# A change to a kernel

A Trainium2 kernel in raw Bass. Each change is traced through the code before it is run; then its result is given, and at the end why.

## The inputs

The reference program's inputs, by name, type and shape:

~~~text
L0_attn_hidden_states: float32 [8, 256, 256]
L0_attn_Wq: float32 [2048, 256]
L0_attn_Wk: float32 [2048, 256]
L0_attn_Wv: float32 [4096, 256]
L0_attn_Wo: float32 [256, 4096]
L0_attn_Wq_conv: float32 [2048, 128, 4]
L0_attn_bq_conv: float32 [2048]
L0_attn_Wk_conv: float32 [2048, 128, 4]
L0_attn_bk_conv: float32 [2048]
L0_attn_Wg: float32 [16, 256]
L0_attn_bg: float32 [16]
L0_attn_Wb: float32 [16, 256]
L0_attn_bb: float32 [16]
L0_ffn_gate_w: float32 [256, 7]
L0_ffn_expert_bias: float32 [7]
L0_ffn_shared_w1: float32 [1, 256, 256]
L0_ffn_shared_w2: float32 [1, 128, 256]
L0_ffn_routed_w1: float32 [7, 256, 256]
L0_ffn_routed_w2: float32 [7, 128, 256]
L1_attn_w_qkv: float32 [768, 256]
L1_attn_w_swiglu: float32 [2048, 256]
L1_attn_w_out: float32 [256, 1024]
L1_ffn_gate_w: float32 [8, 256]
L1_ffn_w1: float32 [8, 176, 256]
L1_ffn_w2: float32 [8, 176, 256]
L1_ffn_w3: float32 [8, 256, 176]
L1_ffn_sw1: float32 [352, 256]
L1_ffn_sw2: float32 [352, 256]
L1_ffn_sw3: float32 [256, 352]
L2_attn_wq: float32 [256, 256]
L2_attn_bq: float32 [256]
L2_attn_wk: float32 [256, 256]
L2_attn_bk: float32 [256]
L2_attn_wv: float32 [256, 256]
L2_attn_bv: float32 [256]
L2_attn_wo: float32 [256, 256]
L2_attn_bo: float32 [256]
L2_ffn_Wsh_up: float32 [2, 256, 128]
L2_ffn_Wsh_down: float32 [2, 128, 256]
L2_ffn_Wrt_up: float32 [16, 256, 128]
L2_ffn_Wrt_down: float32 [16, 128, 256]
L2_ffn_W_router: float32 [256, 16]
L3_attn_Wq: float32 [16, 256]
L3_attn_Wk: float32 [16, 256]
L3_attn_Wog: float32 [256, 256]
L3_attn_Wig: float32 [256, 256]
L3_attn_g_weight: float32 [256]
L3_ffn_W_router: float32 [8, 256]
L3_ffn_W_sgate: float32 [1, 256]
L3_ffn_Ws_gate_up: float32 [256, 1408]
L3_ffn_Ws_down: float32 [704, 256]
L3_ffn_We_gate_up: float32 [8, 256, 352]
L3_ffn_We_down: float32 [8, 176, 256]
~~~

## The kernel

This version passes the check below. Parts that the changes do not touch are left out, as marked.

~~~python
import concourse.bass as bass
from concourse import mybir
from contextlib import ExitStack
F32 = mybir.dt.float32
F32R = mybir.dt.float32r
BF16 = mybir.dt.bfloat16
I32 = mybir.dt.int32
F16 = mybir.dt.float16
ACT = mybir.ActivationFunctionType
ALU = mybir.AluOpType
AX = mybir.AxisListType
P = 128
# ... lines 13 to 16 left out
W = 512
# ... lines 18 to 29 left out
PIECES = 4
# ... lines 31 to 35 left out
PAIR_COL = HEAD_COLS
# ... lines 37 to 55 left out
class Layer:
    def __init__(self, J, act, scale):
        self.J, self.act, self.scale = J, act, scale
        self.cols = 2 * KC * P + D
class Sparse:
    def __init__(self, E, F, J, pre, act, gated, router):
        self.E, self.F, self.J, self.pre, self.act, self.gated, self.router = E, F, J, pre, act, gated, router
        self.ups = 2 if gated else 1
        self.cols = self.ups * KC * P + D
        self.HC = 2 if F > P else 1
        self.hid = F // self.HC
        self.piece = 608 if gated else 512
        self.per = 2 if gated else 1
        self.ecols = self.piece * self.per
        self.base = J * self.cols
        self.width = self.base + E * self.ecols
        self.pieces = J + E * self.per
        self.blocks = (2 * T + E * (P - 1)) // P
        self.steps = NW * J
        self.early = pre * J
        self.late = self.steps - self.early
        self.slots = self.paced()
    def added_in(self, w):
        return max(0, (w + 1) * self.J - self.early)
    def front_of(self, g):
        return max(self.slot_of(GROUP * g + GROUP - 1), self.late + g)
    def slot_of(self, t):
        return self.slots[t]
    def paced(self):
        slots, k = [], 2
        for t in range(NT):
            added = self.added_in(t // (W // P))
            k = max(k, added + 1 if added else 0)
            if slots.count(k) == (1 + k % 2 if k < self.late else 2):
                k += 1
            slots.append(k)
        return slots
class Stage:
    def __init__(self, kind, name, before, tailed):
        self.kind, self.name = kind, name
        self.f = FFNS[name] if kind == 'ffn' else None
        self.m = MOES[name] if kind == 'moe' else None
        self.tailed, self.next = tailed, None
        self.routed = kind == 'moe' or name == 'L0'
        self.router = self.m.router if self.m else 0
        (self.pieces, self.steps, self.ln, self.tr, self.l0, self.moe, self.rt, self.added, self.blocks, self.xd, self.gates) = before
FFNS = {
    'L0': Layer(J=L0_E + 1, act=ACT.Silu, scale=0.5),
    'AFT': Layer(J=L1_DFF // P, act=ACT.Silu, scale=1.0),
}
MOES = {
    'L1': Sparse(E=L1_E, F=L1_I, J=3, pre=2, act=ACT.Silu, gated=True, router=1),
    'L2': Sparse(E=L2_E, F=L2_F, J=L2_SH, pre=3, act=ACT.Gelu, gated=False, router=2),
    'L3': Sparse(E=L3_E, F=L3_I, J=6, pre=2, act=ACT.Silu, gated=True, router=3),
}
FFNW = max(_f.J * _f.cols for _f in FFNS.values())
EXPERTS = NW * L0_E
EARLY_UPS = 2 * len(SHIFTS) + NW
RAW_SLOTS, RAW_COLS = 4, 768
MOEW = max(_m.width for _m in MOES.values())
MAXB = max(_m.blocks for _m in MOES.values())
NBP = 48
# ... lines 118 to 123 stand in the diff
def build(nc, d, out):
    with ExitStack() as ctx:
        def size_of(shape, dt):
            n = 2 if dt in (BF16, F16) else 4
            for s in shape[1:]:
                n *= s
            return -(-n // 64) * 64
        class Region:
            def __init__(self, lo, hi):
                self.hi, self.at = hi, lo
            def put(self, name, shape, dt=F32):
                t = nc.alloc_sbuf_tensor_at(name, shape, dt, offset=self.at)
                self.at += size_of(shape, dt)
                assert self.at <= self.hi, (name, self.at - self.hi)
                return t
        main = Region(-(-nc.sbuf_base // 64) * 64, nc.sbuf_usable_end)
        X = main.put('X', [P, NT, D])
        XTH = main.put('XTH', [P, KC, T], F32R)
        xtl = main.at
        XTL = main.put('XTL', [P, KC, T], F32R)
        RAW = main.put('RAW', [P, RAW_SLOTS, RAW_COLS])
        IDZ = main.put('IDZ', [P, S])
        TAB = main.put('TAB', [P, 2, P])
        ID, BLK, ONE = TAB[:, 0, :], TAB[0:112, 1, 0:112], TAB[0:112, 1, 112:113]
        ONE16 = main.put('ONE16', [P, 16])
        CSH = main.put('CSH', [112, len(SHIFTS)], I32)
        RWS = main.put('RWS', [P, 4, KC, 64], F32R)
        HALVES = main.put('HALVES', [32, 16])
        SEVEN = main.put('SEVEN', [P, 2 * NT], I32)
        SIZES = main.put('SIZES', [P, 8])
        EB = main.put('EB', [P, 8])
        ORD = main.put('ORD', [P, 16])
        ST6 = main.put('ST6', [P, NT, 6])
        MV = main.put('MV', [P, NT, 2])
        VE = main.put('VE', [P, 2 * NT])
        SD = main.put('SD', [P, 2 * NT])
        NB = main.put('NB', [P, NT])
        RS = main.put('RS', [P, 2 * NT])
        TRB = main.put('TRB', [P, 2, P], BF16)
        IOH = main.put('IOH', [P, P], F16)
        IDH = main.put('IDH', [P, NT], F16)
        M128 = main.put('M128', [P, NT])
        RST = main.put('RST', [P, 16, NT])
        W12 = main.put('W12', [P, 2, NT])
        SGT = main.put('SGT', [P, NT])
        POSI = main.put('POSI', [P, 2 * NT], I32)
        IDX = main.put('IDX', [P, NBP], I32)
        EBI = main.put('EBI', [1, NBP], I32)
        xn0 = main.at
        XN = main.put('XN', [P, NT, D])
        a0, a1 = main.at, nc.sbuf_usable_end
        r = Region(a0, a1)
        WH = r.put('WH', [P, FFNW], F32R)
        WL = r.put('WL', [P, FFNW], F32R)
        HID = r.put('HID', [P, L0_E, T])
        sc0 = r.at
# ... lines 180 to 207 left out
        SGS = r.put('SGS', [P, 2, W])
        SHH = r.put('SHH', [P, 2, W], F32R)
        SHL = r.put('SHL', [P, 2, W], F32R)
# ... lines 211 to 255 left out
        HWH = r.put('HWH', [P, 2, ALL_COLS], F32R)
        HWL = r.put('HWL', [P, 2, ALL_COLS], F32R)
# ... lines 258 to 368 left out
        hh_done, h_ready, down_done = sem('hh_done'), sem('h_ready'), sem('down_done')
# ... lines 370 to 397 left out
        pieces = steps = ln = tr = l0 = moe = rt = added = blocks = xd = gates = 0
        for s in STAGES:
            kind, _, name = s.partition(':')
            tailed = len(stages) and stages[-1].kind == 'moe' and kind in ('moe', 'attn1', 'attn2')
            st = Stage(kind, name, (pieces, steps, ln, tr, l0, moe, rt, added, blocks, xd, gates), tailed)
            if tailed:
                stages[-1].next = st
            if kind == 'ffn':
                pieces += st.f.J
                steps += NW * st.f.J
# ... lines 408 to 410 left out
            if kind == 'moe':
                pieces += st.m.pieces
                steps += st.m.steps
                gates += st.m.steps * st.m.gated
# ... lines 415 to 422 left out
            if kind == 'attn0':
                pieces += (HK + 1) * PIECES
                xd += HK * NW
            if kind == 'attn1':
                pieces += KC
                tr += 1
            if kind == 'attn2':
                pieces += 4
                xd += B
            if kind == 'attn3':
                pieces += 10
# ... lines 434 to 442 left out
        def f32(ap):
            return ap.bitcast(F32)
# ... lines 445 to 449 left out
        def xt(k, lo, n):
            return XTH[:, k, bass.ds(lo, n)], XTL[:, k, bass.ds(lo, n)]
# ... lines 452 to 456 left out
        def rows_of(st, t):
            return XNR[:, t % GROUP, :] if st.tailed else XN[:, t, :]
        def banks_of(st):
            return TURN_BANKS if st.routed else RING
        def tables_vector(dve):
# ... lines 462 to 477 left out
            nc.vector.tensor_tensor(RWS[:, :, :, 16:32], RWR[:, :, :, :], f32(RWS[:, :, :, 0:16]), ALU.subtract).then_inc(consts, 1)
        def twice(a):
            return a[:, :].rearrange('p (m t) -> p m t', m=2)
        def front_moments(dve, st, g):
            tiles, part = tiles_of(g)
            if st.tailed:
# ... lines 484 to 511 left out
        def front_norm(act, st, g):
            act.wait_ge(ln_rs, GROUPS * st.ln + g + 1)
            if st.tailed and g:
# ... lines 515 to 520 left out
        def front_store(act, st, g):
            act.wait_ge(xn_ready, st.ln * NT + GROUP * (g + 1))
            rows = XNR[:, :, :] if st.tailed else XN[:, tiles_of(g)[1], :]
            nc.scalar.dma_start(dxn[g * W:(g + 1) * W, :].rearrange('(t p) d -> p t d', p=P), rows).then_inc(xn_out, 16)
        def front_turn(pe, st, p):
# ... lines 526 to 529 left out
            turn_pair(bank[banks[p % len(banks)]], XNR if st.tailed else XN, p, GROUP if st.tailed else NT)
# ... lines 531 to 593 left out
        def pair_low(dve, o, n, p):
            dve.wait_ge(xt_hi, n * HALF + p + 1)
            part = slice(p * 2 * P, (p + 1) * 2 * P)
            nc.vector.tensor_tensor(XTL[:, :, part], o[:, :].rearrange('p (k t) -> p k t', k=KC), f32(XTH[:, :, part]),
                                    ALU.subtract).then_inc(xt_lo, 1)
# ... lines 599 to 610 left out
        def best_two(lo, hi, E):
            n = hi - lo
            le, rk, cb = LE[:, lo:hi, 0:E], RK[:, lo:hi, 0:E], CB[:, lo:hi, 0:E]
            most = SM[:, 2, lo:hi]
# ... lines 615 to 655 left out
        def route0_vector(dve, st):
# ... lines 657 to 663 left out
            step(nc.vector.tensor_scalar(rk, rk, 1.0, None, ALU.subtract))
# ... lines 665 to 677 left out
        def search0_least(dve, st, n):
            dve.wait_ge(nflags, len(SHIFTS) * st.l0 + n + 1)
            step(nc.vector.tensor_scalar(NF[:, :], bank[4][0:112, 0:1], 1.0, 1.0, ALU.max, ALU.subtract))
# ... lines 681 to 691 left out
        def keep0_weights(dve, st, product):
# ... lines 693 to 700 left out
            step(nc.vector.tensor_tensor(flat(KEPT), flat(KEPT), total(1), ALU.subtract))
# ... lines 702 to 710 left out
        def up_tensor(pe, st, j, a, tok):
            ff = st.f
            pe.wait_ge(w_ready, st.pieces + j + 1)
            for m in range(2):
                for k in range(KC):
                    col = j * ff.cols + (m * KC + k) * P
                    last = mm3(bank[2 * m + a][:, :], (WH[:, col:col + P], WL[:, col:col + P]), xt(k, tok, W), k == 0, k == KC - 1)
            return last
        def down_tensor(st, j, a, first, final, low=6):
            col = j * st.f.cols + st.f.cols - D
# ... lines 721 to 726 left out
        def round_tensor(pe, st, i):
            ff = st.f
            before = at(nc.tensor, i, ff.J, st.steps)
            for j in range(ff.J):
                up_tensor(pe, st, j, j % 2, at(nc.tensor, i, W, 0)).then_inc(up_done, 1)
                if j:
                    pe.wait_ge(h_ready, before + j)
# ... lines 734 to 736 left out
        def last_down(pe, st, count):
            pe.wait_ge(h_ready, count)
            down_tensor(st, st.f.J - 1, (st.f.J - 1) % 2, False, True)
        def round_scalar(act, st, i):
            ff = st.f
            before = at(nc.scalar, i, ff.J, st.steps)
            for j in range(ff.J):
# ... lines 744 to 748 left out
                nc.scalar.activation(HH[:, j % 2, :], HF[:, j % 2, :], ACT.Copy).then_inc(hh_done, 1)
        def round_vector(dve, st, i):
            ff = st.f
            before = at(nc.vector, i, ff.J, st.steps)
            for j in range(ff.J):
# ... lines 754 to 761 left out
                dve.wait_ge(hh_done, before + (j + 1))
                nc.vector.tensor_tensor(HL[:, LOW_SLOT[a], :], HF[:, a, :], f32(HH[:, a, :]), ALU.subtract).then_inc(h_ready, 1)
        def add_result(st, tile, low=6):
# ... lines 765 to 773 left out
        def aft_tensor(pe, st):
            pe.wait_ge(xt_lo, st.tr * HALF)
            rounds(pe, round_tensor, st)
            last_down(pe, st, st.steps + NW * st.f.J)
        def aft_vector(dve, st):
            rounds(dve, round_vector, st)
            dve.wait_ge(down_done, st.steps + NW * st.f.J)
# ... lines 781 to 785 left out
        def l0_tensor(pe, st):
            front_tensor(pe, st)
            def up(s):
                w, j = (s, 0) if s < NW else expert_of(s - NW)
                if s >= 2:
                    pe.wait_ge(h_done, st.steps + s - 1)
                up_tensor(pe, st, j, s % 2, w * W).then_inc(up_done, 1)
            def shared_out(w):
                pe.wait_ge(h_ready, st.steps + w + 1)
# ... lines 795 to 797 left out
            def down(i):
# ... lines 799 to 805 left out
                pe.wait_ge(h_ready, st.steps + NW + i + 1)
# ... lines 807 to 828 left out
        def l0_scalar(act, st):
            front_scalar(act, st)
            route0_scalar(act, st)
            def silu(s):
                act.wait_ge(up_done, st.steps + s + 1)
                nc.scalar.activation(GS[:, s % 2, :], bank[s % 2][:, :], ACT.Silu).then_inc(act_done, 1)
            def shared_high(w):
                if w >= 2:
                    act.wait_ge(down_done, st.steps + w - 1)
                act.wait_ge(h_done, st.steps + w + 1)
                nc.scalar.activation(HH[:, w % 2, :], HF[:, w % 2, :], ACT.Copy).then_inc(hh_done, 1)
            def high(i):
                w, j = expert_of(i)
                act.wait_ge(down_done, st.steps + NW + max(i - 2, 0))
                act.wait_ge(h_done, st.steps + NW + i + 1)
                nc.scalar.activation(HH[:, i % 3, :], HID[:, j - 1, w * W:(w + 1) * W], ACT.Copy).then_inc(hh_done, 1)
# ... lines 845 to 867 left out
        def l0_pool(pool, st):
            for i in range(EXPERTS):
                w, j = expert_of(i)
                pool.wait_ge(h_ready, st.steps + NW + i)
                pool.wait_ge(down_done, st.steps + NW + max(i - 2, 0))
                pool.wait_ge(hh_done, st.steps + NW + i + 1)
                nc.gpsimd.tensor_tensor(HL[:, LOW_SLOT[i % 3], :], HID[:, j - 1, w * W:(w + 1) * W], f32(HH[:, i % 3, :]),
                                        ALU.subtract).then_inc(h_ready, 1)
        def l0_vector(dve, st):
            front_vector(dve, st)
            route0_vector(dve, st)
            def product(s):
                w, j = (s, 0) if s < NW else expert_of(s - NW)
                o = HID[:, j - 1, w * W:(w + 1) * W] if j else HF[:, s % 2, :]
                dve.wait_ge(act_done, st.steps + s + 1)
                nc.vector.tensor_tensor(o, GS[:, s % 2, :], bank[2 + s % 2][:, :], ALU.mult).then_inc(h_done, 1)
            def shared_low(w):
                if w >= 2:
                    dve.wait_ge(down_done, st.steps + w - 1)
                dve.wait_ge(hh_done, st.steps + w + 1)
                nc.vector.tensor_tensor(HL[:, LOW_SLOT[w % 2], :], HF[:, w % 2, :], f32(HH[:, w % 2, :]), ALU.subtract).then_inc(h_ready, 1)
            def shared_in(w):
                dve.wait_ge(down_done, st.steps + w + 1)
                add_result(st, w * (W // P)).then_inc(shared_done, 1)
            def added(i):
                w, j = expert_of(i)
                dve.wait_ge(down_done, st.steps + NW + i + 1)
# ... lines 895 to 905 left out
            shared_low(0)
            scores0_kept(dve, st, 1, 1)
            shared_low(1)
            for n in range(SEARCH):
# ... lines 910 to 916 left out
                if 1 <= n < 3:
                    shared_low(n + 1)
# ... lines 919 to 959 left out
        def shared_up(pe, st, s):
            m = st.m
            w, j = divmod(s, m.J)
            if w == 0:
                pe.wait_ge(w_ready, st.pieces + j + 1)
            for u in range(m.ups):
                for k in range(KC):
                    col = j * m.cols + (u * KC + k) * P
# ... lines 968 to 970 left out
        def shared_down(pe, st, s):
            m = st.m
            w, j = divmod(s, m.J)
            col = j * m.cols + m.cols - D
            pe.wait_ge(h_ready, st.steps + s + 1)
            if j == 0 and st.added + w:
                pe.wait_ge(shared_added, st.added + w)
            for u in range(W // P):
                hid = slice(u * P, (u + 1) * P)
                last = mm3(bank[6 + u // 2][:, (u % 2) * D:(u % 2 + 1) * D],
                           (SHH[:, s % 2, hid], SHL[:, s % 2, hid]), (MWH[:, col:col + D], MWL[:, col:col + D]),
# ... lines 982 to 996 left out
        def moe_tensor(pe, st):
            m = st.m
            F2 = m.ups * m.F
            if not st.tailed:
                front_tensor(pe, st)
            for s in range(m.early):
# ... lines 1003 to 1013 left out
            if m.early == 6:
                moe_inverse(pe, st, 2)
            shared_down(pe, st, m.early - 1)
            if m.early == 6:
# ... lines 1018 to 1059 left out
            pe.wait_ge(w_ready, st.pieces + m.pieces)
            cols = []
            for b in range(m.blocks + 3 * LAGS):
                if b < m.blocks:
                    if b % CHUNK == 0:
                        cols += expert_columns(m, b)
                    turn(b)
                if LAGS <= b < m.blocks + LAGS:
                    up(b - LAGS, cols[b - LAGS])
                if 2 * LAGS <= b < m.blocks + 2 * LAGS:
                    turn_hidden(b - 2 * LAGS)
                if 3 * LAGS <= b:
                    down(b - 3 * LAGS, cols[b - 3 * LAGS])
            nx = st.next
            for k in range(m.front_of(GROUPS - 1) + (5 if nx else 1)):
# ... lines 1075 to 1086 left out
                if k < m.late:
                    shared_up(pe, st, m.early + k)
                if 1 <= k <= m.late:
                    shared_down(pe, st, m.early + k - 1)
# ... lines 1091 to 1096 left out
        def shared_scalar(act, st, s):
            a = s % 2
            act.wait_ge(up_done, st.steps + s + 1)
            nc.scalar.activation(SGS[:, a, :], bank[a][:, :], st.m.act).then_inc(act_done, 1)
            if st.m.gated:
                act.wait_ge(h_done, st.gates + s + 1)
            else:
                act.wait_ge(act_done, st.steps + s + 1)
            nc.scalar.activation(SHH[:, a, :], SGS[:, a, :], ACT.Copy).then_inc(hh_done, 1)
        def piece_of(m, j):
            return (j * m.cols, m.cols) if j < m.J else (m.base + (j - m.J) * m.piece, m.piece)
        def pieces_by(m, s):
            return m.pieces if s == m.early else max(min(m.J, 4), -(-m.pieces * s // m.early))
        def pieces_high(act, st, lo, hi):
            for j in range(lo, hi):
                n = st.pieces + j
                at_, cols = piece_of(st.m, j)
                act.wait_ge(raw_in[n % RAW_SLOTS], 16 * (n // RAW_SLOTS + 1))
                nc.scalar.activation(MWH[:, at_:at_ + cols], RAW[:, n % RAW_SLOTS, 0:cols], ACT.Copy).then_inc(w_hi, 1)
        def moe_scalar(act, st):
            m = st.m
            if not st.tailed:
                front_scalar(act, st)
            if st.tailed:
# ... lines 1121 to 1128 left out
            for s in range(m.early):
                shared_scalar(act, st, s)
                if st.tailed:
                    pieces_high(act, st, pieces_by(m, s), pieces_by(m, s + 1))
# ... lines 1133 to 1158 left out
            for k in range(m.front_of(GROUPS - 1) + (4 if nx else 1)):
                if k < m.late:
                    shared_scalar(act, st, m.early + k)
# ... lines 1162 to 1187 left out
        def moe_shift(dve, st):
# ... lines 1189 to 1192 left out
            nc.vector.tensor_tensor(ML1[:, :, 0:E], lg, MS[:, 0, :].unsqueeze(2).to_broadcast([P, NT, E]), ALU.subtract).then_inc(routed, 1)
# ... lines 1194 to 1196 left out
            dve.wait_ge(r_exp, st.moe + 1)
            step(nc.vector.tensor_reduce(MS[:, 1, :], me, AX.X, ALU.add))
            step(nc.vector.reciprocal(MS[:, 1, :], MS[:, 1, :]))
            step(nc.vector.scalar_tensor_tensor(me, me, 0.5, MS[:, 1, :].unsqueeze(2).to_broadcast([P, NT, E]), ALU.mult, ALU.mult))
            moe_best(st, 0)
        def moe_second(dve, st):
            E = st.m.E
            step(nc.vector.scalar_tensor_tensor(MT[:, :, 0:E], MM[:, 0, :, 0:E], -4.0, ME[:, :, 0:E], ALU.mult, ALU.add))
            moe_best(st, 1)
            nc.vector.tensor_tensor(MB[:, 0:E, :].rearrange('p e t -> p t e'), MM[:, 0, :, 0:E], MM[:, 1, :, 0:E], ALU.add).then_inc(routed, 1)
        def moe_places(dve, st):
            E = st.m.E
            flat = lambda t: t[:, 0:E, :].rearrange('p e t -> p (e t)')
            before, totals = slots_of(st, 0, E), slots_of(st, 1, E)
            dve.wait_ge(r_prefix, st.moe + 1)
            step(nc.vector.tensor_tensor_scan(flat(SCN), flat(RST), bank[COUNT][:, 256:256 + E * NT], 0.0, ALU.mult, ALU.add))
            some = PRD[:, 0, 0:E, :]
            step(nc.vector.tensor_tensor(some, SCN[:, 0:E, NT - 1:NT].to_broadcast([P, E, NT]),
                                         M128[:, :].unsqueeze(1).to_broadcast([P, E, NT]), ALU.is_gt))
            step(nc.vector.tensor_reduce(NBL[:, 0:E], some, AX.X, ALU.add))
            step(nc.vector.tensor_tensor_scan(CBE[:, 0:E], ONE16[:, 0:E], NBL[:, 0:E], 0.0, ALU.mult, ALU.add))
            step(nc.vector.tensor_tensor(EBE[:, 0:E], CBE[:, 0:E], NBL[:, 0:E], ALU.subtract))
            step(nc.vector.tensor_tensor(SCN[:, 0:E, :], SCN[:, 0:E, :], totals, ALU.subtract))
            step(nc.vector.tensor_tensor(SCN[:, 0:E, :], SCN[:, 0:E, :], before, ALU.add))
            step(nc.vector.scalar_tensor_tensor(SCN[:, 0:E, :], EBE[:, 0:E].unsqueeze(2).to_broadcast([P, E, NT]), float(P),
                                                SCN[:, 0:E, :], ALU.mult, ALU.add))
        def moe_slots(dve, st):
            E = st.m.E
            step(nc.vector.tensor_tensor(PRD[:, :, :, 0:E], MM[:, :, :, 0:E],
                                         SCN[:, 0:E, :].rearrange('p e t -> p t e').unsqueeze(1).to_broadcast([P, 2, NT, E]), ALU.mult))
            step(nc.vector.tensor_reduce(POS[:, :].rearrange('p (c t) -> p c t', c=2), PRD[:, :, :, 0:E], AX.X, ALU.add))
            step(nc.vector.tensor_copy(POSI[:, :], POS[:, :]))
            step(nc.vector.tensor_tensor(PBI[:, :], POSI[:, :], SEVEN[:, :], ALU.logical_shift_right))
            nc.vector.tensor_tensor(BLH[:, :], PBI[:, :], ONE16[:, 0:1].to_broadcast([P, 2 * NT]), ALU.mult)
            step(nc.vector.scalar_tensor_tensor(LOH[:, :], PBI[:, :], -float(P), POS[:, :], ALU.mult, ALU.add))
        def moe_hot(dve, st, c):
            chunks = 2 * NT // CHUNK
            cols = slice(c * CHUNK, (c + 1) * CHUNK)
            tiles = slice(c * CHUNK % NT, c * CHUNK % NT + CHUNK)
            if c >= 2:
                dve.wait_ge(r_hot_read, chunks * st.moe + c - 1)
            step(nc.vector.tensor_tensor(HOT[:, :, :], BLH[:, cols].unsqueeze(2).to_broadcast([P, CHUNK, NBP]),
                                         IOH[:, 0:NBP].unsqueeze(1).to_broadcast([P, CHUNK, NBP]), ALU.is_equal))
            step(nc.vector.tensor_tensor(AHOT[:, c % 2, :, :], HOT[:, :, :],
                                         IDH[:, tiles].unsqueeze(2).to_broadcast([P, CHUNK, NBP]), ALU.mult))
            nc.vector.tensor_tensor(BHOT[:, c % 2, :, :], LOH[:, cols].unsqueeze(2).to_broadcast([P, CHUNK, P]),
                                    IOH[:, :].unsqueeze(1).to_broadcast([P, CHUNK, P]), ALU.is_equal).then_inc(r_hot, 1)
        def moe_experts(dve, st):
            m = st.m
            ebc = EBC[:, :, 0:m.E]
            step(nc.vector.tensor_tensor(ebc, IOH[0:1, 0:NBP].unsqueeze(2).to_broadcast([1, NBP, m.E]),
                                         CBE[0:1, 0:m.E].unsqueeze(1).to_broadcast([1, NBP, m.E]), ALU.is_ge))
            step(nc.vector.tensor_reduce(EBF[:, :], ebc, AX.X, ALU.add))
            ecols, base = (SIZES[0:1, 2 * m.router + i:2 * m.router + i + 1].to_broadcast([1, NBP]) for i in range(2))
            step(nc.vector.scalar_tensor_tensor(EBF[:, :], EBF[:, :], float(m.E - 1), ecols, ALU.min, ALU.mult))
            nc.vector.tensor_tensor(EBI[:, :], EBF[:, :], base, ALU.add).then_inc(routed, 1)
# ... lines 1253 to 1270 stand in the diff
                o = bank[6 + q][:, :].rearrange('p (t d) -> p t d', t=2)
                tile = w * (W // P) + 2 * q
                if st.name == 'L3':
                    for t in range(2):
                        x = X[:, tile + t, :]
                        last = nc.vector.scalar_tensor_tensor(x, o[:, t, :], SGT[:, tile + t:tile + t + 1], x, ALU.mult, ALU.add)
                else:
                    x = X[:, tile:tile + 2, :]
                    last = nc.vector.scalar_tensor_tensor(x, o, 0.5, x, ALU.mult, ALU.add)
            last.then_inc(shared_added, 1)
        def combine(dve, st, t, c):
            n = NT * st.moe + t
            x = X[:, t, :]
            weighted = YG[:, (2 * n + c) % YGS, :]
            if c == 0:
                if t % (W // P) == 0:
                    dve.wait_ge(shared_added, st.added + t // (W // P) + 1)
                dve.wait_ge(y_in[n % (YGS // 2)], 32 * (n // (YGS // 2) + 1))
                nc.vector.scalar_tensor_tensor(x, weighted, W12[:, 0, t:t + 1], x, ALU.mult, ALU.add).then_inc(half_added, 1)
            else:
                dve.wait_ge(half_added, n + 1)
                nc.vector.scalar_tensor_tensor(x, weighted, W12[:, 1, t:t + 1], x, ALU.mult, ALU.add).then_inc(x_done, 1)
        def moe_vector(dve, st):
            m = st.m
            if not st.tailed:
                front_vector(dve, st)
# ... lines 1297 to 1303 stand in the diff
                    moe_second(dve, st)
                if s == 1:
                    moe_places(dve, st)
                if s == 2:
                    moe_slots(dve, st)
                    moe_hot(dve, st, 0)
                if s == 3:
                    moe_hot(dve, st, 1)
                    moe_experts(dve, st)
                if s == 4:
                    moe_hot(dve, st, 2)
                if s == 5:
                    moe_hot(dve, st, 3)
                if s == (5 if m.early == 6 else 7):
                    moe_index(dve, st)
            shared_add(dve, st, m.pre - 1)
            def low(b):
                n = st.blocks + b
                dve.wait_ge(b_xhi, n + 1)
                nc.vector.tensor_tensor(GL[:, b % DEEP, :], bank[X_BANK[b % 2]][:, 0:D], f32(GH[:, b % DEEP, :]),
                                        ALU.subtract).then_inc(b_xlo, 1)
            def product(b):
                dve.wait_ge(b_act, st.blocks + b + 1)
                nc.vector.tensor_tensor(HB[:, b % DEEP, 0:m.F], HB[:, b % DEEP, 0:m.F], bank[UP_BANK[b % 2]][:, m.F:2 * m.F], ALU.mult).then_inc(b_hid, 1)
            def hidden_low(b):
                dve.wait_ge(b_hhi, st.blocks + b + 1)
                nc.vector.tensor_tensor(HTL[0:m.hid, b % DEEP, 0:m.HC, :],
                                        bank[TURNED_BANK[b % 2]][0:m.hid, 0:m.HC * P].rearrange('p (c t) -> p c t', t=P),
                                        f32(HTH[0:m.hid, b % DEEP, 0:m.HC, :]), ALU.subtract).then_inc(b_hlo, 1)
            def keep(b):
                n = st.blocks + b
                dve.wait_ge(b_down, n + 1)
                if n >= 3:
                    dve.wait_ge(y_out[n % 3], 16 * (n // 3))
                nc.vector.tensor_copy(YS[:, n % 3, :], bank[DOWN_BANK[b % 2]][:, 0:D]).then_inc(b_kept, 1)
            for b in range(m.blocks + 3 * LAGS):
                if b < m.blocks:
                    low(b)
                if m.gated and LAGS <= b < m.blocks + LAGS:
                    product(b - LAGS)
                if 2 * LAGS <= b < m.blocks + 2 * LAGS:
                    hidden_low(b - 2 * LAGS)
                if 3 * LAGS <= b:
                    keep(b - 3 * LAGS)
            nx = st.next
            for k in range(m.front_of(GROUPS - 1) + (3 if nx else 1)):
                tiles = [t for t in range(NT) if k == m.slot_of(t)]
                if k < m.late:
                    shared_product(dve, st, m.early + k)
                for g in range(GROUPS if nx else 0):
                    done = m.front_of(g)
                    if k == done + 1:
                        front_deviations(dve, nx, g)
                    if k == done + 2:
                        front_low(dve, nx, 2 * g)
                        front_low(dve, nx, 2 * g + 1)
# ... lines 1360 to 1366 stand in the diff
                for t in tiles:
                    combine(dve, st, t, 1)
# ... lines 1369 to 1385 stand in the diff
                n = st.blocks + b
                if n >= XGS:
                    pool.wait_ge(b_turned, n - XGS + 1)
                nc.gpsimd.indirect_dma_start(MXG[:, n % XGS, :], None, dxn, bass.IndirectOffsetOnAxis(ap=IDX[:, b:b + 1], axis=0)
                                             ).then_inc(x_in[n % XGS], 16)
            last = st.blocks + m.blocks
            for i in range(3):
                pool.wait_ge(y_out[i], 16 * ((last - i + 2) // 3))
            for t in range(NT):
                if t >= YGS // 2:
                    pool.wait_ge(x_done, st.xd + t - YGS // 2 + 1)
                for c in range(2):
                    i = 2 * (NT * st.moe + t) + c
                    nc.gpsimd.indirect_dma_start(YG[:, i % YGS, :], None, dyo[0:m.blocks * P, :],
                                                 bass.IndirectOffsetOnAxis(ap=POSI[:, c * NT + t:c * NT + t + 1], axis=0)
                                                 ).then_inc(y_in[i // 2 % (YGS // 2)], 16)
        def moe_sync(sp, st):
            m = st.m
            for j in range(m.pieces):
                n = st.pieces + j
                if n >= RAW_SLOTS:
                    sp.wait_ge(w_ready, n - RAW_SLOTS + 1)
                if j < m.J:
                    sp.dma_start(RAW[:, n % RAW_SLOTS, 0:m.cols], d['s' + st.name][j, :, :]).then_inc(raw_in[n % RAW_SLOTS], 16)
                else:
                    sp.dma_start(RAW[:, n % RAW_SLOTS, 0:m.piece], d['e' + st.name][j - m.J, :, :]).then_inc(raw_in[n % RAW_SLOTS], 16)
            for b in range(m.blocks):
                n = st.blocks + b
                sp.wait_ge(b_kept, n + 1)
                sp.dma_start(dyo[b * P:(b + 1) * P, :], YS[:, n % 3, :]).then_inc(y_out[n % 3], 16)
        def gates_tensor(pe, st, n):
            if n == 0:
                pe.wait_ge(prepared, 6)
            pe.wait_ge(xt_lo, st.tr * HALF + 2 * n + 2)
            for k in range(KC):
                last = mm3(bank[n][0:2 * HK, :], (WBGH[:, k, :], WBGL[:, k, :]), xt(k, n * W, W), k == 0, k == KC - 1)
            if n == NW - 1:
                last.then_inc(gates_t, 1)
        def attn0_tensor(pe, st):
            nc.tensor.sem_inc(pv_done, NW)
            def scores(s, done):
                pe.wait_ge(qk_ready, done * 2 + 2 * (s + 1))
                if not (isinstance(done, int) and done + s == 0):
                    pe.wait_ge(x_done, done + (st.xd + s))
                for b in range(2):
                    t0 = b * S
                    mm3(bank[6 + b][:, 0:S], (KH[:, t0:t0 + P], KL[:, t0:t0 + P]),
                        (QH[:, t0:t0 + S], QL[:, t0:t0 + S]), True, True)
                    last = mm3(bank[6 + b][:, S:TRI], (KH[:, t0 + P:t0 + S], KL[:, t0 + P:t0 + S]),
                               (QH[:, t0 + P:t0 + S], QL[:, t0 + P:t0 + S]), True, True)
                last.then_inc(sc_done, 1)
            def result(s, done):
                a = s % 2
                pe.wait_ge(p_ready, done + (s + 1))
                for b in range(2):
                    o = bank[6 + b]
                    v = lambda t: (VH[:, a, 2 * b + t, :], VL[:, a, 2 * b + t, :])
                    p = lambda lo: (PH[:, b, lo:lo + P], PL[:, b, lo:lo + P])
# ... lines 1444 to 1447 left out
            def pair(i):
# ... lines 1449 to 1451 left out
                pieces = at(nc.tensor, i, 2 * PIECES, st.pieces)
                def weights(hh, col, n=P):
                    return HWH[:, hh, col:col + n], HWL[:, hh, col:col + n]
                for s in range(STEPS):
                    hh, n = divmod(s, NW)
                    if n == 0:
                        pe.wait_ge(w_ready, pieces + PIECES * (hh + 1))
# ... lines 1459 to 1513 left out
        def attn0_scalar(act, st):
# ... lines 1515 to 1522 left out
            def pair(i):
# ... lines 1524 to 1526 left out
                for s in range(STEPS):
# ... lines 1528 to 1541 left out
                    for q in PIECES_AT[n]:
                        act.wait_ge(raw_in[q], at(nc.scalar, i, 32, 16 * (st.pieces // PIECES + hh + 2)))
# ... lines 1544 to 1568 left out
        def attn0_prepare(dve, st):
            for hi in (QPH, QPL):
                nc.vector.memset(hi[:, :, 0:CK - 1].bitcast(F32), 0.0).then_inc(prepared, 1)
            for hi in (KEH, KEL):
                nc.vector.memset(hi[:, :, :, 0:1].bitcast(F32), 0.0).then_inc(prepared, 1)
# ... lines 1574 to 1576 left out
            nc.vector.tensor_tensor(WBGL[:, :, :], WBG[:, :, :], f32(WBGH[:, :, :]), ALU.subtract).then_inc(prepared, 1)
        def attn0_vector(dve, st):
# ... lines 1579 to 1588 left out
            def values_lo(s, o, done):
                dve.wait_ge(v_hi, done * 2 + (2 * s + o + 1))
                return nc.vector.tensor_tensor(VL[:, s % 2, 2 * o:2 * o + 2, :], bank[4 + o][:, :].rearrange('p (t d) -> p t d', t=2),
                                               f32(VH[:, s % 2, 2 * o:2 * o + 2, :]), ALU.subtract)
# ... lines 1593 to 1598 left out
            def scores_lo(s, done):
                dve.wait_ge(p_hi, done + (s + 1))
                nc.vector.tensor_tensor(PL[:, :, :], PF[:, :, :], f32(PH[:, :, :]), ALU.subtract).then_inc(p_ready, 1)
# ... lines 1602 to 1608 left out
            def pair(i):
# ... lines 1610 to 1612 left out
                for s in range(STEPS):
                    hh, n = divmod(s, NW)
                    if n == 0:
                        dve.wait_ge(m_hi, heads + (hh + 1))
                        nc.vector.tensor_tensor(ML[:, :, :], bank[4][:, :].rearrange('p (k d) -> p k d', k=KC),
                                                f32(MH[:, :, :]), ALU.subtract).then_inc(m_ready, 1)
                    dve.wait_ge(pre_hi, done * 3 + (3 * s + 1))
                    nc.vector.tensor_tensor(QPL[:, :, CK - 1:CK - 1 + S], bank[0][:, :].rearrange('p (b t) -> p b t', b=2),
                                            f32(QPH[:, :, CK - 1:CK - 1 + S]), ALU.subtract).then_inc(pre_ready, 1)
# ... lines 1622 to 1624 left out
                    nc.vector.tensor_tensor(DF[:, 0, :, 1:H2], pre[:, 1, :, 0:H2 - 1], evens()[:, :, 1:H2], ALU.subtract)
                    nc.vector.tensor_tensor(DF[:, 1, :, :], pre[:, 1], evens(), ALU.subtract).then_inc(d_done, 1)
                    dve.wait_ge(pre_hi, done * 3 + (3 * s + 3))
                    nc.vector.tensor_tensor(KEL[:, EVEN, :, 1:1 + H2], pre[:, 0], f32(KEH[:, EVEN, :, 1:1 + H2]),
                                            ALU.subtract).then_inc(pre_ready, 1)
# ... lines 1630 to 1649 left out
        def attn0_pool(pool, st):
            def tap_sums(parity, pairs):
                taps = RAW[:, 1, 0:CK * P].rearrange('p (j two c) -> p j two c', two=2, c=P)
                both = RAW[:, 1:RAW_SLOTS:2, PIECE:PIECE + P]
                hi, lo = (a[:, parity, PAIR_COL:PAIR_COL + 2 * P].rearrange('p (j c) -> p j c', c=P) for a in (HWH, HWL))
                nc.gpsimd.tensor_tensor(both, taps[:, :, 0, :], taps[:, :, 1, :], ALU.add).then_inc(pair_split, 1)
                nc.gpsimd.tensor_tensor(hi, taps[:, :, 0, :], taps[:, :, 1, :], ALU.add).then_inc(pair_split, 1)
                pool.wait_ge(pair_split, pairs + 2)
                nc.gpsimd.tensor_tensor(lo, both, f32(hi), ALU.subtract)
            def piece_lo(parity, slot, split):
                part = slice(slot * PIECE, (slot + 1) * PIECE)
                pool.wait_ge(w_hi, split)
                nc.gpsimd.tensor_tensor(HWL[:, parity, part], RAW[:, slot, 0:PIECE], f32(HWH[:, parity, part]),
                                        ALU.subtract).then_inc(w_ready, 1)
            rounds = st.pieces // PIECES
            for q in range(PIECES):
# ... lines 1666 to 1669 left out
                piece_lo(0, q, st.pieces + q + 1)
            pool.wait_ge(ld_c, 160)
            nc.gpsimd.tensor_copy(HBIAS[:, 0, :], CBIAS[:, 0, :]).then_inc(bias_in, 1)
            with pool.Fori(0, PAIRS) as i:
                done = nc.gpsimd.snap(i * STEPS)
                for s in range(STEPS):
                    hh, n = divmod(s, NW)
                    pool.wait_ge(d_hi, done + (s + 1))
                    nc.gpsimd.tensor_tensor(KEL[:, 0:2, :, 1:1 + H2], DF[:, :, :, :], f32(KEH[:, 0:2, :, 1:1 + H2]),
                                            ALU.subtract).then_inc(d_lo, 1)
# ... lines 1680 to 1684 left out
                    for q in PIECES_AT[n]:
                        piece_lo(1 - hh, q, done + (st.pieces + PIECES * (hh + 1) + q + 1))
# ... lines 1687 to 1689 left out
                    for q, (src, hi, lo) in enumerate(((QG, QH, QL), (KS, KH, KL))):
                        pool.wait_ge(qk_hi, done * 2 + (2 * s + q + 1))
                        nc.gpsimd.tensor_tensor(lo[:, :], src[:, :], f32(hi[:, :]), ALU.subtract).then_inc(qk_ready, 1)
        def attn0_sync(sp, st):
# ... lines 1694 to 1696 left out
            for q in range(PIECES):
                sp.wait_ge(w_ready, st.pieces + q - RAW_SLOTS + 1)
# ... lines 1699 to 1703 left out
            def spread_rows(n, rows, gates):
                cols = slice(n * W, (n + 1) * W)
                sp.dma_start(BB[:, cols], dgates[rows, cols].to_broadcast([P, W])).then_inc(rows_in[n], 16)
                sp.dma_start(GB[:, cols], dgates[gates, cols].to_broadcast([P, W])).then_inc(rows_in[n], 16)
            for n in range(NW):
                spread_rows(n, slice(0, 1), slice(HK, HK + 1))
            with sp.Fori(0, PAIRS) as i:
                for hh in range(2):
                    for q in range(PIECES):
                        sp.wait_ge(w_ready, i * (2 * PIECES) + (st.pieces + PIECES * (hh + 1) + q - RAW_SLOTS + 1))
# ... lines 1714 to 1740 left out
        def attn1_tensor(pe, st):
            pe.wait_ge(w_ready, st.pieces + KC)
# ... lines 1743 to 1859 left out
        def attn1_pool(pool, st):
# ... lines 1861 to 1864 left out
            for t in range(NT):
# ... lines 1866 to 1868 left out
                nc.gpsimd.tensor_tensor(WFL[:, t % 4, :], WF[:, t % 4, :], f32(WFH[:, t % 4, :]), ALU.subtract).then_inc(aft_pool, 1)
# ... lines 1870 to 1906 left out
        def attn2_tensor(pe, st):
# ... lines 1908 to 1975 left out
            def values(quad):
# ... lines 1977 to 1982 left out
                for lo, left in ((0, lambda t, i, j: VX[:, t, QUAD * c + i, j, :]), (S, lambda t, i, j: ONEX[:, j, :])):
                    for t, (all_q, cols) in enumerate(((slice(0, S), slice(0, S)), (slice(P, S), slice(S, TRI)))):
                        for n in range(QUAD * quad, QUAD * quad + QUAD):
                            _, i, j = place_of(n)
                            o = bank[2][32 * i:32 * i + 32, lo:lo + S]
                            last = nc.tensor.matmul(o[:, all_q], left(t, i, j), PT[:, n % RING3, cols], start=lo == 0 and t == 0 and r == 0,
                                                    stop=lo == S and t == 1 and r == PER_HALF - 1)
                last.then_inc(s_pv, QUAD)
            pe.wait_ge(xt_lo, (st.tr + 1) * HALF)
            pe.wait_ge(w_ready, st.pieces + 4)
# ... lines 1993 to 2043 left out
        def attn2_vector(dve, st):
            def low(half):
                dve.wait_ge(qk_high, 2 * (half + 1))
                for m in range(2):
                    c = half % KC
                    nc.vector.scalar_tensor_tensor(QKL[:, m, c, :], bank[1][:, m * S:(m + 1) * S], ABIAS[:, m, c:c + 1],
                                                   f32(QKH[:, m, c, :]), ALU.add, ALU.subtract).then_inc(qk_low, 1)
# ... lines 2051 to 2066 left out
            def over_least(n):
                dve.wait_ge(s_masked, n + 1)
                part = SX[:, n % RING2, 0:P]
                nc.vector.tensor_scalar(part, part, MN[:, n % RING2, 0:1], None, ALU.subtract).then_inc(s_less0, 1)
# ... lines 2071 to 2113 left out
        def attn2_pool(pool, st):
# ... lines 2115 to 2126 left out
            def over_least(n):
                pool.wait_ge(s_masked, n + 1)
                part = SX[:, n % RING2, P:TRI]
                nc.gpsimd.tensor_scalar(part, part, MN[:, n % RING2, 1:2], None, ALU.subtract).then_inc(s_less1, 1)
            def result_low(half):
                c = half % KC
                pool.wait_ge(o_hi, half + 1)
                nc.gpsimd.tensor_tensor(OTL[:, c, :], ON[:, c, :], f32(OTH[:, c, :]), ALU.subtract).then_inc(o_lo, 1)
# ... lines 2135 to 2152 left out
        def attn3_tensor(pe, st):
            pe.wait_ge(xt_lo, (st.tr + 1) * HALF)
            for m in range(2):
                for k in range(KC):
                    for b in range(B):
                        n = (m * KC + k) * B + b
                        w = slice(n % 4 * P, (n % 4 + 1) * P)
                        if n % 4 == 0:
                            pe.wait_ge(w_ready, st.pieces + n // 4 + 1)
# ... lines 2162 to 2164 left out
            pe.wait_ge(w_ready, st.pieces + 10)
# ... lines 2166 to 2205 left out
        def attn3_scalar(act, st):
            for n in range(POOL_PIECES, 10):
                slot = st.pieces + n
# ... lines 2209 to 2238 left out
        def attn3_vector(dve, st):
            dve.wait_ge(w_ready, st.pieces + POOL_PIECES)
            for n in range(POOL_PIECES, 10):
                dve.wait_ge(gw_hi, n - POOL_PIECES + 1)
                nc.vector.tensor_tensor(GWL[:, n, :], RAW[:, (st.pieces + n) % RAW_SLOTS, 0:512], f32(GWH[:, n, :]),
                                        ALU.subtract).then_inc(w_ready, 1)
# ... lines 2245 to 2272 left out
            with dve.Fori(0, B // 2) as i:
# ... lines 2274 to 2277 left out
                for a in range(2):
                    dve.wait_ge(go_hi, two + (a + 1))
                    nc.vector.tensor_tensor(GTL[:, a, :, :], bank[2 + a][:, :].rearrange('p (c t) -> p c t', c=KC), f32(GTH[:, a, :, :]),
                                            ALU.subtract).then_inc(go_lo, 1)
# ... lines 2282 to 2305 left out
        def load_pieces(sp, st, src, count, cols):
            for j in range(count):
                n = st.pieces + j
                if n >= RAW_SLOTS:
                    sp.wait_ge(w_ready, n - RAW_SLOTS + 1)
                sp.dma_start(RAW[:, n % RAW_SLOTS, 0:cols], src[j, :, :]).then_inc(raw_in[n % RAW_SLOTS], 16)
        @block.sync
        def _(sp):
# ... lines 2314 to 2324 left out
            for st in stages:
                if st.kind == 'ffn':
                    load_pieces(sp, st, d['w' + st.name], st.f.J, st.f.cols)
# ... lines 2328 to 2348 left out
        def split_pieces(pool, st, count, cols, hi, lo):
            for j in range(count):
                n = st.pieces + j
                slot = RAW[:, n % RAW_SLOTS, 0:cols]
                pool.wait_ge(raw_in[n % RAW_SLOTS], 16 * (n // RAW_SLOTS + 1))
                nc.gpsimd.tensor_copy(hi(j), slot).then_inc(w_hi, 1)
                pool.wait_ge(w_hi, n + 1)
                nc.gpsimd.tensor_tensor(lo(j), slot, f32(hi(j)), ALU.subtract).then_inc(w_ready, 1)
        @block.gpsimd
        def _(pool):
            for st in stages:
                if st.xd:
                    pool.wait_ge(x_done, st.xd)
                if st.kind == 'moe':
                    moe_pool(pool, st)
# ... lines 2364 to 2373 left out
                if st.kind == 'ffn':
                    cols = st.f.cols
                    split_pieces(pool, st, st.f.J, cols, lambda j: WH[:, j * cols:(j + 1) * cols],
                                 lambda j: WL[:, j * cols:(j + 1) * cols])
# ... lines 2378 to 2380 left out
        def _(pe):
            pe.wait_ge(ld_c, 112)
            for st in stages:
# ... lines 2384 to 2389 left out
                if st.kind.startswith('attn') and not st.tailed:
# ... lines 2391 to 2400 left out
        def _(act):
            for st in stages:
# ... lines 2403 to 2408 left out
                if st.kind.startswith('attn') and not st.tailed:
# ... lines 2410 to 2419 left out
        def _(dve):
            for st in stages:
# ... lines 2422 to 2429 left out
                if st.kind.startswith('attn') and not st.tailed:
# ... lines 2431 to 2535 left out
~~~

## The check

Each version is built for the chip and then run in the instruction-level simulator with its race detector on. The run must end, and the outputs must be finite and agree with the reference within bounds. A version can fail by a data race, a semaphore race, a deadlock, NaN or inf, wrong values, a read of memory that it has not written, or a refusal by the build. The simulator fills memory that was never written with NaN and refuses most reads of bytes that still belong to an earlier tile.

## Change 1, to the kernel above

~~~diff
--- before.py
+++ after.py
@@ -118,6 +118,7 @@
 CHUNK = 8
 XGS, YGS = 4, 8
 LAGS, DEEP = 2, 3
+LOWS_BY_VECTOR = 2
 GROUP = W // P
 GROUPS = NT // GROUP
 STAGES = ['ffn:L0','attn0','ffn:L0','moe:L1','attn1','ffn:AFT','moe:L1','moe:L2','attn2','moe:L2','moe:L3','attn3','moe:L3']
@@ -1253,18 +1254,15 @@
         def moe_index(dve, st):
             dve.wait_ge(r_hot_read, 2 * NT // CHUNK * (st.moe + 1))
             nc.vector.tensor_copy(IDX[:, :], bank[LOGIT][:, INDEX_COL:INDEX_COL + NBP]).then_inc(routed, 1)
-        def shared_vector(dve, st, s):
-            shared_product(dve, st, s)
-            shared_low(dve, st, s)
         def shared_product(dve, st, s):
             a = s % 2
             dve.wait_ge(act_done, st.steps + s + 1)
             if st.m.gated:
                 nc.vector.tensor_tensor(SGS[:, a, :], SGS[:, a, :], bank[2 + a][:, :], ALU.mult).then_inc(h_done, 1)
-        def shared_low(dve, st, s):
+        def shared_low(queue, engine, st, s):
             a = s % 2
-            dve.wait_ge(hh_done, st.steps + s + 1)
-            nc.vector.tensor_tensor(SHL[:, a, :], SGS[:, a, :], f32(SHH[:, a, :]), ALU.subtract).then_inc(h_ready, 1)
+            queue.wait_ge(hh_done, st.steps + s + 1)
+            engine.tensor_tensor(SHL[:, a, :], SGS[:, a, :], f32(SHH[:, a, :]), ALU.subtract).then_inc(h_ready, 1)
         def shared_add(dve, st, w):
             dve.wait_ge(down_done, st.steps + st.m.J * (w + 1))
             for q in range(2):
@@ -1297,7 +1295,9 @@
             moe_shift(dve, st)
             moe_first(dve, st)
             for s in range(m.early):
-                shared_vector(dve, st, s)
+                shared_product(dve, st, s)
+                if s < LOWS_BY_VECTOR:
+                    shared_low(dve, nc.vector, st, s)
                 if s % m.J == 0 and s:
                     shared_add(dve, st, s // m.J - 1)
                 if s == 0:
@@ -1360,7 +1360,7 @@
                 for t in tiles:
                     combine(dve, st, t, 0)
                 if k < m.late:
-                    shared_low(dve, st, m.early + k)
+                    shared_low(dve, nc.vector, st, m.early + k)
                 for w in range(m.pre, NW):
                     if k == m.added_in(w):
                         shared_add(dve, st, w)
@@ -1369,17 +1369,24 @@
                 for g in range(GROUPS if nx else 0):
                     if k == m.front_of(g):
                         front_moments(dve, nx, g)
-        def moe_pool(pool, st):
-            m = st.m
-            for j in range(m.pieces):
+        def pieces_low(pool, st, lo, hi):
+            for j in range(lo, hi):
                 n = st.pieces + j
-                at_, cols = piece_of(m, j)
+                at_, cols = piece_of(st.m, j)
                 if not st.tailed:
                     pool.wait_ge(raw_in[n % RAW_SLOTS], 16 * (n // RAW_SLOTS + 1))
                     nc.gpsimd.tensor_copy(MWH[:, at_:at_ + cols], RAW[:, n % RAW_SLOTS, 0:cols]).then_inc(w_hi, 1)
                 pool.wait_ge(w_hi, n + 1)
                 nc.gpsimd.tensor_tensor(MWL[:, at_:at_ + cols], RAW[:, n % RAW_SLOTS, 0:cols], f32(MWH[:, at_:at_ + cols]),
                                         ALU.subtract).then_inc(w_ready, 1)
+        def moe_pool(pool, st):
+            m = st.m
+            pieces_low(pool, st, 0, m.pieces if not st.tailed else min(m.J, 4))
+            for s in range(m.early):
+                if s >= LOWS_BY_VECTOR:
+                    shared_low(pool, nc.gpsimd, st, s)
+                if st.tailed:
+                    pieces_low(pool, st, pieces_by(m, s), pieces_by(m, s + 1))
             pool.wait_ge(xn_out, 16 * GROUPS * (st.moe + 1))
             pool.wait_ge(routed, 4 * st.moe + 4)
             for b in range(m.blocks):
~~~

### Trace

1. The diff, hunk by hunk.
   - Hunk 1 adds `LOWS_BY_VECTOR = 2`.
   - Hunk 2 removes `shared_vector` and gives `shared_low` a queue and an engine. It touches SGS, SHH, SHL, `hh_done` and `h_ready`.
   - Hunk 3: Vector's early loop calls `shared_product` always and `shared_low` only for s = 0 and 1.
   - Hunk 4: the late loop passes `nc.vector`, the same work as before.
   - Hunk 5 moves Pool's piece loop into `pieces_low`. For s >= 2 Pool runs `shared_low`. In tailed stages the pieces are spread over the early steps. It touches MWH, MWL, RAW, `raw_in`, `w_hi`, `w_ready`, SGS, SHH, SHL, `hh_done` and `h_ready`.

2. Operand legality of the moved op. `engine.tensor_tensor(SHL[:, a, :], SGS[:, a, :], f32(SHH[:, a, :]), ALU.subtract)` has three SBUF operands of [128, 512]. SGS is F32 and SHL is F32R. No PSUM bank is involved, which GpSimd could not reach. `l0_pool` already does the same kind of subtract on GpSimd. This is legal. Names: all calls pass four arguments, and `shared_vector` has no remaining printed caller.

3. Piece counts. `pieces_by(m, 0)` is `max(min(J, 4), 0)` = min(J, 4), equal to the upper bound of Pool's first call. At s = early-1 the upper bound is `pieces_by(m, early)` = `m.pieces`. Every piece is covered once and in order, so `w_ready` still counts n + 1. Untailed stages do all `m.pieces` first, as before.

4. Can the interleaved pieces deadlock with ACT? ACT runs `shared_scalar(act, st, s)` and then `pieces_high(pieces_by(m, s), pieces_by(m, s + 1))`. Pool runs low(s) and then the same range. Pool's low(s) waits for `hh_done` >= st.steps+s+1, which ACT's `shared_scalar(s)` gives before its pieces. A piece n on ACT needs RAW slot n % 4, released by `w_ready` >= n-3. Pool gives that either in an earlier range or in this one, once low(s) is past. For J = 6 (L3), up(4) needs five pieces. The ACT side was already spread by the same formula and Pool trails it only by low(s), which needs up(s) and not a later up. ACT's initial pieces for tailed stages are in left-out lines. The printed lines show no cycle.

5. Can Vector and Pool wait on each other? Vector's `shared_add(s // J - 1)` at s = 3 for L1 waits `down_done` >= steps+3. down(2) waits `h_ready` >= steps+3, that is Pool's low(2), which needs `hh_done` 3. In L1 that needs `h_done` 3 from product(2), which Vector issued earlier. There is no cycle. At the end `shared_add(m.pre - 1)` needs all early downs, hence Pool's low(early-1), whose inputs are also issued before. There is no cycle there.

6. Buffer reuse with Pool as writer. low(s+2) overwrites SHL[a], which down(s) read. low(s+2) needs `hh_done` s+3, hence `up_done` s+3. In the late loop `shared_up(k)` stands before `shared_down(k-1)`, so up(s+2) follows down(s) on PE, and matmuls complete in program order. If the early loop has this order, the reuse holds as long as every `h_ready` count means what it says. The return to Vector at s = early is also ordered: Vector has passed `shared_add(m.pre - 1)`, which needs every early down.

7. The handoff of `h_ready` from Vector to Pool at s = 2, gated case (L1, L3). Is Vector's increment of low(1) before Pool's increment of low(2)? ACT waits `act.wait_ge(h_done, st.gates + s + 1)`, with s = 2 giving gates+3. That increment is on product(2), queued on Vector behind low(1). The Trainium skill states that VectorE's queue is strict FIFO, and that a next op which is not held may start before the earlier one has finished. It does not plainly state that completion increments keep queue order across operations. Both operations have the same [128, 512] size, and moe_places or further operations stand between them with waits (`step`) on Vector. So in the gated stages low(1) is done well before product(2).

8. The same handoff in L2, where `gated=False`. `shared_product` then only waits on `act_done` and issues nothing. ACT takes the other branch, `act.wait_ge(act_done, st.steps + s + 1)`, its own semaphore. So `hh_done` = steps+3 depends on `up_done` = steps+3 and on ACT alone. What does up(2) depend on?
   - PE, in the order the late loop shows: up(0), up(1), down(0), up(2), down(1).
   - down(0) waits `h_ready` >= steps+1, which is Vector's low(0).
   - down(1), which waits for `h_ready` >= steps+2, comes after up(2).
   - The early loop's body is left out (1003 to 1013). The `shared_down(pe, st, m.early - 1)` after it agrees with that order.

   Hence up(2), ACT's SHH(2) and `hh_done` 3 can all complete with low(1) not yet done.

9. Times on Vector in L2. After low(0) Vector runs `moe_second(dve, st)`: a `scalar_tensor_tensor`, `moe_best(st, 1)` and an add, with `step` waits. Only then come product(1)'s wait and low(1). A routing matmul on PE may wait for `routed` from moe_second before up(2). Even so, `routed` is incremented before low(1) is issued, so it orders nothing after low(1). The `r_prefix` wait is on Vector's side, after low(1), so it gives no edge from low(1) towards PE.

10. Does Pool's own queue supply the missing order? In `moe_pool`, before low(2) Pool only does `pieces_low`, whose waits are `raw_in` and `w_hi`. In the tailed L2 stage `w_hi` comes from ACT's `pieces_high`. In the untailed one it comes from Pool itself. Neither waits on Vector's low(1). So Pool's low(2) increment of `h_ready` and Vector's low(1) increment are concurrent.

11. Consequence. With `h_ready` at steps+1 after low(0), either increment can make it steps+2, which is the value down(1) waits for: `pe.wait_ge(h_ready, st.steps + s + 1)` with s = 1. If Pool is first, down(1) reads `SHL[:, 1, hid]` before Vector has written it. Before the change a single queue made all the early increments, so the count named the step. No count-based wait now distinguishes them.

12. Weighing. Legality, piece counts, RAW slots and the late loop close. The finding is the unordered pair of `h_ready` increments from two engines in L2 against down(1)'s wait. The data race on SHL follows from the same hole but is met through that wait, so the semaphore fault ranks first. What remains open is whether left-out lines order up(2) after low(1), which the late loop's pattern makes unlikely. The forecast is a semaphore race on `h_ready` in the first moe:L2 stage.

Verdict before the run: it fails with a semaphore race (chance of passing: 10 in 100).

### Result

The version failed with a semaphore race.

~~~text
SemaphoreRace: Pool (I-2660) increments semaphore 168:h_ready from 122 to 123 and is not ordered after PE (I-15368)'s wait for it >= 122, which can be met by DVE (I-39376) (incremented it to 122) and also by this update: on hardware the wait may pass after either.
~~~

## Trying a fix

Steps 8, 10 and 11 found this fault: Vector's low(1) makes the 122 that down(1) awaits, Pool's low(2) makes 123. The repair must order Pool's increment after Vector's. A wait on `h_ready` before Pool's `shared_low` does so, as `l0_pool` already does.

~~~diff
--- before.py
+++ after.py
@@ -1385,4 +1385,5 @@
             for s in range(m.early):
                 if s >= LOWS_BY_VECTOR:
+                    pool.wait_ge(h_ready, st.steps + s)
                     shared_low(pool, nc.gpsimd, st, s)
                 if st.tailed:
~~~

At s = 2 Pool waits for both Vector increments, so its own comes after those that down(1)'s wait counts; later waits count Pool's preceding low as well. The return to Vector stays ordered by `shared_add`. The new risk is a cycle in tailed stages, where pieces now also follow low(1), but low(1) needs only up(1), whose pieces are in Pool's first range. Left-out lines and a fault hidden in a later stage keep some doubt. Chance of passing: 87 in 100.

The patched version passed the check.

The run confirms that no race is left under the check, though the patched version was not run on a chip. The patch cures the fault: the wait at s = 2 puts Pool's increment after both of Vector's. From s = 3 it waits for Pool's own preceding low, an overlap given up that this fault did not require. "low(1) needs only up(1)" is false: on Vector's queue low(1) also stands behind `moe_second(dve, st)`. "The repair must order Pool's increment after Vector's" is too strict: ordering it after PE's wait would also remove this race.

## Why change 1 failed

For a wait for at least a count, an increment that it did not count is safe when it is ordered after the wait, or after the increments that the wait counted. It races when it is ordered after neither and the wait can also be met by it. The message states the case where both are missing. Before the change one Vector queue made all the early increments of `h_ready`, so each count named its step.

Results on a chip could be wrong too: the engines run independently, and the printed code shows nothing else to hold PE back. That outcome was not run.

The trace in hindsight. Steps 8 and 10 decided it, and both hold: neither ACT's `act_done` wait nor Pool's `raw_in` and `w_hi` waits order low(2) after low(1). Steps 6, 8 and 9 rested on PE's left-out early loop; the first result settles that nothing there orders Pool's increment behind PE's wait. Step 12's "first moe:L2 stage" remains likely, since the sizes that fix `st.steps` are left out. Step 7 left open whether completion increments keep queue order, and the results do not prove it. The early read of `SHL`, the second fault named, is closed in the patched version by the same wait, which restores the meaning of the count.

To carry over. When later increments of a counted semaphore move to another engine, check in each branch, such as gated and ungated, that the new engine's first increment is ordered either after the old engine's last or after each wait that counts on the old engine's increments; if it is ordered after neither and such a wait can also be met by it, the wait can pass on the new engine's increment in place of the old engine's.
